# A change to a kernel

A Trainium2 kernel in Tile for eight cores. Each change is traced through the code before it is run; then its result is given, and at the end why.

## The inputs

From the reference program:

~~~python
kernel_name = 'mk_adaln_d1_jaxref_r8_dc369e'
~~~

The reference program's inputs, by name, type and shape, before any split over the cores:

~~~text
L0_attn_x: bfloat16 [16, 256, 128]
L0_attn_WQ_w: bfloat16 [128, 128]
L0_attn_WQ_b: bfloat16 [128]
L0_attn_WK_w: bfloat16 [128, 128]
L0_attn_WK_b: bfloat16 [128]
L0_attn_WV_w: bfloat16 [128, 128]
L0_attn_WV_b: bfloat16 [128]
L0_attn_Wo_w: bfloat16 [128, 128]
L0_attn_Wo_b: bfloat16 [128]
L0_ffn_router_w: bfloat16 [8, 128]
L0_ffn_w_fc: bfloat16 [8, 128, 512]
L0_ffn_b_fc: bfloat16 [8, 512]
L0_ffn_w_proj: bfloat16 [8, 512, 128]
L0_ffn_b_proj: bfloat16 [8, 128]
L0_c: bfloat16 [16, 128]
L0_wmod: bfloat16 [128, 768]
~~~

## The kernel

This version passes the check below.

~~~python
import numpy as np
from concourse import mybir
F32 = mybir.dt.float32
BF = mybir.dt.bfloat16
U32 = mybir.dt.uint32
I32 = mybir.dt.int32
AF = mybir.ActivationFunctionType
ALU = mybir.AluOpType
CORES = ("core_a", "core_b", "hbm")
def input_shard_spec():
    return {"L0_attn_x": (CORES, None, None), "L0_c": (CORES, None)}
def _consts():
    import ml_dtypes
    rmt = np.zeros((128, 128), np.float32)
    for e in range(128):
        h, d = divmod(e, 8)
        if d < 4:
            rmt[e, h * 8 + d + 4] = 1.0
        else:
            rmt[e, h * 8 + d - 4] = -1.0
    freq = 1.0 / 10000.0 ** (2.0 * np.arange(4, dtype=np.float32) / 8)
    ang = np.arange(256, dtype=np.float32)[:, None] * freq[None, :].astype(np.float32)
    cos, sin = np.cos(ang), np.sin(ang)
    d = np.arange(128) % 4
    bfc = np.concatenate([np.eye(128, dtype=np.float32), rmt, cos.T[d], sin.T[d]], 1).astype(ml_dtypes.bfloat16)
    head_in_tile = (np.arange(128) % 32) // 8
    hm = (head_in_tile[:, None] == np.arange(4)[None, :]).astype(np.float32)
    iota8 = np.tile(np.arange(8, dtype=np.float32)[None, :], (128, 2))
    f = np.concatenate([hm, iota8], 1).astype(np.float32)
    return np.ascontiguousarray(bfc), np.ascontiguousarray(f)
def kernel(tc, ins, outs):
    nc = tc.nc
    cb_np, cf_np = _consts()
    cb_d = nc.inline_tensor(cb_np, name="constb")
    cf_d = nc.inline_tensor(cf_np, name="constf")
    SPLIT = (0, 1, 2)
    JOINT = (3, 4, 5, 6, 7)
    with (
        tc.sbuf_pool(name="c", bufs=1) as cp,
        tc.sbuf_pool(name="w", bufs=2) as wp,
        tc.psum_pool(name="pm", bufs=1) as pm,
        tc.psum_pool(name="po", bufs=1) as po,
        tc.manual_schedule(),
    ):
        nc.scalar.preload_act_table_set("natural_log_exp_and_others")
        epst = cp.tile([128, 1], F32, name="epst")
        nc.vector.memset(epst[:], 1e-5)
        x = cp.tile([128, 2, 2, 128], BF, name="x")
        xv = ins["L0_attn_x"].rearrange("b (p i) c -> p b (i c)", i=2)
        xd = x[:].rearrange("p b i c -> p b (i c)")
        xn = cp.tile([128, 2, 2, 128], BF, name="xn")
        xnv = ins["L0_attn_x"].rearrange("b (i p) c -> b p i c", p=128)
        ct = cp.tile([2, 128], BF, name="ct")
        cbt = cp.tile([128, 768], BF, name="cbt")
        wmod = cp.tile([128, 768], BF, name="wmod")
        wqk = cp.tile([128, 2, 128], BF, name="wqk")
        bqk2 = cp.tile([2, 128], BF, name="bqk2")
        bvo2 = cp.tile([2, 128], BF, name="bvo2")
        cft = cp.tile([128, 20], F32, name="cft")
        wv = cp.tile([128, 128], BF, name="wv")
        wo = cp.tile([128, 128], BF, name="wo")
        rw = cp.tile([8, 128], BF, name="rw")
        bfr = cp.tile([32, 128], BF, name="bfr")
        bpj = cp.tile([8, 128], BF, name="bpj")
        wfc = cp.tile([128, 8, 512], BF, name="wfc")
        wpj = cp.tile([128, 8, 4, 128], BF, name="wpj")
        nc.gpsimd.dma_start(out=wmod[:], in_=ins["L0_wmod"][:, :])
        nc.sync.dma_start(out=ct[:], in_=ins["L0_c"][:, :])
        nc.sync.dma_start(out=xn[:, 0], in_=xnv[0])
        nc.sync.dma_start(out=cbt[:], in_=cb_d[:])
        nc.sync.dma_start(out=wqk[:, 1, :], in_=ins["L0_attn_WK_w"][:, :])
        nc.sync.dma_start(out=wqk[:, 0, :], in_=ins["L0_attn_WQ_w"][:, :])
        nc.sync.dma_start(out=xn[:, 1], in_=xnv[1])
        nc.sync.dma_start(out=cft[:], in_=cf_d[:])
        nc.sync.dma_start(out=wv[:], in_=ins["L0_attn_WV_w"][:, :])
        nc.sync.dma_start(out=wo[:], in_=ins["L0_attn_Wo_w"][:, :])
        for i, n in enumerate(("V", "o")):
            nc.sync.dma_start(out=bvo2[i : i + 1, :], in_=ins[f"L0_attn_W{n}_b"][:].unsqueeze(0))
        nc.sync.dma_start(out=xd, in_=xv)
        nc.sync.dma_start(out=rw[:], in_=ins["L0_ffn_router_w"][:, :])
        nc.sync.dma_start(out=bfr[:], in_=ins["L0_ffn_b_fc"].rearrange("e (k p) -> (e k) p", p=128))
        nc.sync.dma_start(out=bpj[:], in_=ins["L0_ffn_b_proj"][:, :])
        for h in range(2):
            nc.sync.dma_start(out=wfc[:, 4 * h : 4 * h + 4, :], in_=ins["L0_ffn_w_fc"][4 * h : 4 * h + 4].rearrange("e c h -> c e h"))
            nc.sync.dma_start(
                out=wpj[:, 4 * h : 4 * h + 4, :, :],
                in_=ins["L0_ffn_w_proj"][4 * h : 4 * h + 4].rearrange("e (k p) c -> p e k c", p=128),
            )
        rmt = cbt[:, 128:256]
        cosT = cbt[:, 256:512]
        sinT = cbt[:, 512:768]
        hm = cft[:, 0:4]
        iota8 = cft[:, 4:12]
        ones = cp.tile([128, 128], BF, name="ones")
        nc.vector.memset(ones[:], 1.0)
        idt = cp.tile([128, 128], BF, name="idt")
        nc.gpsimd.affine_select(
            out=idt[:], in_=ones[:], pattern=[[1, 128]], base=0, channel_multiplier=-1, compare_op=ALU.is_equal, fill=0.0
        )
        ident = idt[:]
        for i, n in enumerate(("Q", "K")):
            nc.gpsimd.dma_start(out=bqk2[i : i + 1, :], in_=ins[f"L0_attn_W{n}_b"][:].unsqueeze(0))
        zero = cp.tile([128, 288], BF, name="zero")
        vaug = cp.tile([128, 4, 16, 9], BF, name="vaug")
        nc.vector.memset(zero[:], 0.0)
        nc.vector.memset(vaug[:], 1.0)
        def layernorm(src, z):
            st = wp.tile([128, 2, 6], F32, name="st")
            mv = wp.tile([128, 2, 2], F32, name="mv")
            y = wp.tile([128, 2], F32, name="lny")
            v = wp.tile([128, 2], F32, name="lnv")
            t = wp.tile([128, 2], F32, name="lnt")
            for i in range(2):
                nc.vector.bn_stats(out=st[:, i, :], in_=src[:, i, :])
            yield
            for i in range(2):
                nc.vector.bn_aggr(out=mv[:, i, :], in_=st[:, i, :])
            nc.vector.tensor_scalar(out=v[:], in0=mv[:, :, 1], scalar1=1e-5, scalar2=None, op0=ALU.add)
            yield
            nc.vector.tensor_scalar(
                out=y[:].bitcast(I32), in0=v[:].bitcast(I32), scalar1=-0.5, scalar2=float(0x5F3759DF), op0=ALU.mult, op1=ALU.add
            )
            yield
            for _ in range(2):
                nc.vector.tensor_tensor(out=t[:], in0=y[:], in1=y[:], op=ALU.mult)
                yield
                nc.vector.scalar_tensor_tensor(out=t[:], in0=t[:], scalar=-0.5, in1=v[:], op0=ALU.mult, op1=ALU.mult)
                yield
                nc.vector.scalar_tensor_tensor(out=y[:], in0=t[:], scalar=1.5, in1=y[:], op0=ALU.add, op1=ALU.mult)
                yield
            for i in range(2):
                nc.vector.tensor_scalar(
                    out=z[:, i, :], in0=src[:, i, :], scalar1=mv[:, i, 0:1], scalar2=y[:, i : i + 1], op0=ALU.subtract, op1=ALU.mult
                )
        def run(g, n=None):
            k = 0
            for _ in g:
                k += 1
                if k == n:
                    return
        pp_ctx = tc.psum_pool(name="pp", bufs=1)
        pp = pp_ctx.__enter__()
        def stats(src):
            st = wp.tile([128, 2, 6], F32, name="st")
            mv = wp.tile([128, 2, 2], F32, name="mv")
            y = wp.tile([128, 2], F32, name="lny")
            for i in range(2):
                nc.vector.bn_stats(out=st[:, i, :], in_=src[:, i, :])
            yield mv, y
            for i in range(2):
                nc.vector.bn_aggr(out=mv[:, i, :], in_=st[:, i, :])
            yield
            nc.scalar.activation(y[:], mv[:, :, 1], AF.Ln, bias=epst[:])
            nc.scalar.activation(y[:], y[:], AF.Exp, scale=-0.5)
            yield
        def normalize(src, z, i, mv, y):
            nc.vector.tensor_scalar(
                out=z[:, i, :], in0=src[:, i, :], scalar1=mv[:, i, 0:1], scalar2=y[:, i : i + 1], op0=ALU.subtract, op1=ALU.mult
            )
        z0 = wp.tile([128, 2, 128], BF, name="z")
        z1 = wp.tile([128, 2, 128], BF, name="z")
        sg = cp.tile([128, 4, 2], F32, name="sg")
        sil = cp.tile([128, 2, 2], F32, name="sil")
        sp = cp.tile([128, 3, 2], BF, name="sp")
        mod = cp.tile([128, 6, 2], F32, name="mod")
        mod1 = cp.tile([128, 2, 2], F32, name="mod1")
        wqkT = cp.tile([128, 2, 256], BF, name="wqkT")
        bcol = cp.tile([128, 4], BF, name="bcol")
        bqk = cp.tile([128, 4], F32, name="bqk")
        hT = cp.tile([128, 2, 256], BF, name="hT")
        qm = cp.tile([128, 2, 4, 256], BF, name="qm")
        kT = cp.tile([128, 2, 256], BF, name="kT")
        wvT = cp.tile([128, 128], BF, name="wvT")
        pz = [pp.tile([128, 128], BF, name=f"pz{i}") for i in range(2)]
        pqk = pp.tile([128, 2, 256], F32, name="pqk")
        pmod = pp.tile([128, 6, 2], F32, name="pmod")
        pk = pp.tile([128, 2, 256], F32, name="pk")
        pq = pp.tile([128, 2, 256], F32, name="pq")
        def modmm(js):
            for j in js:
                for t in range(3):
                    nc.tensor.matmul(pmod[:, j, :], lhsT=wmod[:, j * 128 : (j + 1) * 128], rhs=sp[:, t, :], start=(t == 0), stop=(t == 2))
        pt = pm.tile([128, 2], BF, name="pA", tag="A")
        nc.tensor.transpose(pt[:], ct[:], ident[0:2, 0:2])
        nc.vector.tensor_scalar(out=sg[:, 0, :], in0=pt[:], scalar1=-1.0, scalar2=80.0, op0=ALU.mult, op1=ALU.min)
        nc.scalar.activation(sg[:, 1, :], sg[:, 0, :], AF.Exp)
        g0 = stats(xn[:, 0])
        s0 = next(g0)
        nc.vector.tensor_scalar(out=sg[:, 2, :], in0=sg[:, 1, :], scalar1=1.0, scalar2=None, op0=ALU.add)
        next(g0)
        nc.vector.reciprocal(sg[:, 3, :], sg[:, 2, :])
        next(g0)
        nc.vector.tensor_tensor(out=sil[:, 0, :], in0=sg[:, 3, :], in1=pt[:], op=ALU.mult)
        nc.vector.tensor_copy(sp[:, 0, :], sil[:, 0, :])
        nc.vector.tensor_tensor(out=sil[:, 1, :], in0=sil[:, 0, :], in1=sp[:, 0, :], op=ALU.subtract)
        normalize(xn[:, 0], z0, 0, *s0)
        nc.vector.tensor_copy(sp[:, 1, :], sil[:, 1, :])
        normalize(xn[:, 0], z0, 1, *s0)
        nc.vector.tensor_tensor(out=sp[:, 2, :], in0=sil[:, 1, :], in1=sp[:, 1, :], op=ALU.subtract)
        for w in (1, 0):
            nc.tensor.matmul(pqk[:, w, :], lhsT=wqk[:, w, :], rhs=cbt[:, 0:256], start=True, stop=True)
        nc.scalar.copy(wqkT[:, 1, :], pqk[:, 1, :])
        pbc = pm.tile([128, 2], BF, name="pA", tag="A")
        nc.tensor.transpose(pbc[:], bqk2[:], ident[0:2, 0:2])
        modmm((1, 0))
        for i in range(2):
            nc.tensor.transpose(pz[i][:], z0[:, i, :], ident)
        modmm((2, 5, 3, 4))
        nc.scalar.activation(mod[:, 0:2, :], pmod[:, 0:2, :], AF.Copy)
        nc.vector.tensor_scalar(out=mod1[:, 0, :], in0=pmod[:, 1, :], scalar1=1.0, scalar2=None, op0=ALU.add)
        nc.scalar.copy(bcol[:, 0:2], pbc[:])
        nc.scalar.activation(hT[:, 0, 128:256], pz[1][:], AF.Identity, scale=mod1[:, 0, 0:1], bias=mod[:, 0, 0:1])
        nc.vector.tensor_scalar(out=hT[:, 0, 0:128], in0=pz[0][:], scalar1=mod1[:, 0, 0:1], scalar2=mod[:, 0, 0:1], op0=ALU.mult, op1=ALU.add)
        nc.scalar.copy(wqkT[:, 0, :], pqk[:, 0, :])
        nc.scalar.activation(mod[:, 2:6, :], pmod[:, 2:6, :], AF.Copy)
        gsg = cp.tile([128, 2, 2], F32, name="gsg")
        gv = cp.tile([128, 3, 2], F32, name="gv")
        dg = cp.tile([128, 6, 128], BF, name="dg")
        bvf = cp.tile([128, 2], F32, name="bvf")
        graw = mod[:].rearrange("p (a b) t -> p a b t", b=3)[:, :, 2, :]
        nc.gpsimd.tensor_scalar(out=gsg[:], in0=graw, scalar1=0.0, scalar2=2.0, op0=ALU.is_ge, op1=ALU.mult)
        nc.gpsimd.tensor_scalar(out=gsg[:], in0=gsg[:], scalar1=-1.0, scalar2=None, op0=ALU.add)
        nc.gpsimd.tensor_tensor(out=gv[:, 0:2, :], in0=graw, in1=gsg[:], op=ALU.mult)
        nc.gpsimd.tensor_scalar(out=gv[:, 0:2, :], in0=gv[:, 0:2, :], scalar1=0.25, scalar2=None, op0=ALU.max)
        nc.gpsimd.tensor_tensor(out=gv[:, 0:2, :], in0=gv[:, 0:2, :], in1=gsg[:], op=ALU.mult)
        g1 = stats(xn[:, 1])
        s1 = next(g1)
        next(g1)
        pbr = pm.tile([128, 8], F32, name="pA", tag="A")
        nc.tensor.matmul(pbr[:, 0:2], lhsT=ident, rhs=bcol[:, 0:2], start=True, stop=True)
        nc.tensor.matmul(pbr[:, 2:4], lhsT=rmt, rhs=bcol[:, 0:2], start=True, stop=True)
        nc.scalar.copy(bqk[:], pbr[:, 0:4])
        for r in range(2):
            nc.tensor.matmul(pk[:, r, :], lhsT=wqkT[:, 1, 128 * r : 128 * r + 128], rhs=hT[:, 0, :], start=True, stop=True)
        for r in range(2):
            nc.tensor.matmul(pq[:, r, :], lhsT=wqkT[:, 0, 128 * r : 128 * r + 128], rhs=hT[:, 0, :], start=True, stop=True)
        next(g1)
        pwv = pm.tile([128, 130], BF, name="pA", tag="A")
        nc.tensor.transpose(pwv[:, 0:128], wv[:], ident)
        nc.tensor.transpose(pwv[:, 128:130], bvo2[:], ident[0:2, 0:2])
        nc.scalar.copy(wvT[:], pwv[:, 0:128])
        nc.scalar.copy(bvf[:], pwv[:, 128:130])
        t1 = wp.tile([128, 256], BF, name="t1")
        t2 = wp.tile([128, 256], BF, name="t2")
        nc.vector.scalar_tensor_tensor(out=t1[:], in0=pk[:, 0, :], scalar=bqk[:, 1:2], in1=cosT, op0=ALU.add, op1=ALU.mult)
        nc.vector.scalar_tensor_tensor(out=t2[:], in0=pk[:, 1, :], scalar=bqk[:, 3:4], in1=sinT, op0=ALU.add, op1=ALU.mult)
        nc.gpsimd.tensor_tensor(out=kT[:, 0, :], in0=t1[:], in1=t2[:], op=ALU.add)
        nc.gpsimd.tensor_tensor(out=gv[:, 2, :], in0=gv[:, 0, :], in1=bvf[:, 1:2].broadcast_to([128, 2]), op=ALU.mult)
        nc.gpsimd.affine_select(
            out=dg[:], in_=gv[:].rearrange("p a b -> p (a b)").unsqueeze(2).broadcast_to([128, 6, 128]), pattern=[[0, 6], [1, 128]],
            base=0, channel_multiplier=-1, compare_op=ALU.is_equal, fill=0.0,
        )
        q2 = wp.tile([128, 2, 256], BF, name="q2")
        for r in range(2):
            nc.scalar.activation(q2[:, r, :], pq[:, r, :], AF.Identity, bias=bqk[:, 2 * r : 2 * r + 1])
        pv = pm.tile([128, 2, 128], F32, name="pA", tag="A")
        for i in range(2):
            nc.tensor.matmul(pv[:, i, :], lhsT=hT[:, 0, 128 * i : 128 * i + 128], rhs=wvT[:], start=True, stop=True)
        t1 = wp.tile([128, 256], BF, name="t1")
        t2 = wp.tile([128, 256], BF, name="t2")
        t3 = wp.tile([128, 256], BF, name="t3")
        nc.vector.tensor_tensor(out=t1[:], in0=q2[:, 0, :], in1=cosT, op=ALU.mult)
        nc.vector.tensor_tensor(out=t2[:], in0=q2[:, 1, :], in1=sinT, op=ALU.mult)
        nc.vector.tensor_tensor(out=t3[:], in0=t1[:], in1=t2[:], op=ALU.add)
        def qmask(b, t, i):
            nc.vector.tensor_scalar(out=qm[:, b, i, :], in0=t[:], scalar1=hm[:, i : i + 1], scalar2=None, op0=ALU.mult)
        qmask(0, t3, 0)
        nc.scalar.copy(vaug[:, 0:2, :, 0:8], pv[:].rearrange("p i (h d) -> p i h d", d=8))
        for i in range(2):
            normalize(xn[:, 1], z1, i, *s1)
        qmask(0, t3, 1)
        pp_ctx.__exit__(None, None, None)
        pb_ctx = tc.psum_pool(name="pb", bufs=3)
        pb = pb_ctx.__enter__()
        woT = cp.tile([128, 2, 128], BF, name="woT")
        xb = cp.tile([128, 2, 2, 128], F32, name="xb")
        gbB = cp.tile([128, 2, 128], F32, name="gbB")
        rwT = cp.tile([128, 8], BF, name="rwT")
        bfc = cp.tile([128, 32], F32, name="bfc")
        def prep_rows():
            pbo = pm.tile([128, 40], BF, name="pA", tag="A")
            nc.tensor.transpose(pbo[:, 0:8], rw[:], ident[0:8, 0:8])
            nc.tensor.transpose(pbo[:, 8:40], bfr[:], ident[0:32, 0:32])
            nc.vector.tensor_copy(rwT[:], pbo[:, 0:8])
            nc.vector.tensor_copy(bfc[:], pbo[:, 8:40])
        def pre1_h():
            p = pm.tile([128, 2, 128], BF, name="pA", tag="A")
            for i in range(2):
                nc.tensor.transpose(p[:, i, :], z1[:, i, :], ident)
            nc.vector.tensor_scalar(
                out=hT[:, 1, :].rearrange("c (i p) -> c i p", i=2), in0=p[:], scalar1=mod1[:, 0, 1:2], scalar2=mod[:, 0, 1:2],
                op0=ALU.mult, op1=ALU.add,
            )
        t4 = cp.tile([128, 256], BF, name="t4")
        def pre1_qk(w):
            b = 1
            ps = pm.tile([128, 2, 256], F32, name="pA", tag="A")
            for r in range(2):
                nc.tensor.matmul(ps[:, r, :], lhsT=wqkT[:, w, 128 * r : 128 * r + 128], rhs=hT[:, 1, :], start=True, stop=True)
            t1 = wp.tile([128, 256], BF, name="t1")
            t2 = wp.tile([128, 256], BF, name="t2")
            nc.vector.scalar_tensor_tensor(out=t1[:], in0=ps[:, 0, :], scalar=bqk[:, w : w + 1], in1=cosT, op0=ALU.add, op1=ALU.mult)
            nc.vector.scalar_tensor_tensor(out=t2[:], in0=ps[:, 1, :], scalar=bqk[:, 2 + w : 3 + w], in1=sinT, op0=ALU.add, op1=ALU.mult)
            nc.vector.tensor_tensor(out=(kT[:, 1, :] if w == 1 else t4[:]), in0=t1[:], in1=t2[:], op=ALU.add)
            if w == 0:
                qmask(1, t4, 0)
        def pre1_v():
            pv = pm.tile([128, 2, 128], F32, name="pA", tag="A")
            for i in range(2):
                nc.tensor.matmul(pv[:, i, :], lhsT=hT[:, 1, 128 * i : 128 * i + 128], rhs=wvT[:], start=True, stop=True)
            nc.vector.tensor_copy(vaug[:, 2:4, :, 0:8], pv[:].rearrange("p i (h d) -> p i h d", d=8))
        def prep_wo():
            p = pm.tile([128, 4, 128], F32, name="pA", tag="A")
            nc.tensor.matmul(p[:, 0:2, :], lhsT=wo[:], rhs=dg[:, 0:2, :], start=True, stop=True)
            nc.tensor.matmul(p[:, 2:4, :], lhsT=ones[:], rhs=dg[:, 4:6, :], start=True, stop=True)
            nc.vector.tensor_copy(woT[:], p[:, 0:2, :])
            for b in range(2):
                nc.vector.tensor_tensor(out=xb[:, b], in0=p[:, 2 + b, :].unsqueeze(1).broadcast_to([128, 2, 128]), in1=x[:, b], op=ALU.add)
            nc.vector.tensor_scalar(out=mod1[:, 1, :], in0=mod[:, 4, :], scalar1=1.0, scalar2=None, op0=ALU.add)
        def prep_gb():
            p = po.tile([128, 2, 128], F32, name="pg", tag="M")
            nc.tensor.matmul(p[:], lhsT=ones[:], rhs=dg[:, 2:4, :], start=True, stop=True)
            nc.vector.tensor_copy(gbB[:], p[:])
        x1 = cp.tile([128, 4, 128], F32, name="x1")
        h2T = cp.tile([128, 4, 128], BF, name="h2T")
        comb = cp.tile([128, 4, 8], F32, name="comb")
        acc = cp.tile([128, 4, 128], F32, name="acc")
        def mid(b, o):
            bs = slice(2 * b, 2 * b + 2)
            rc = wp.tile([128, 2, 16], F32, name="rc")
            nc.vector.reciprocal(rc[:], o[:, :, :, 8])
            yield
            on = wp.tile([128, 2, 16, 8], BF, name="on")
            nc.vector.tensor_tensor(
                out=on[:], in0=o[:, :, :, 0:8], in1=rc[:].unsqueeze(3).broadcast_to([128, 2, 16, 8]), op=ALU.mult,
            )
            yield
            p = po.tile([128, 2, 128], BF, name="pA", tag="M")
            for i in range(2):
                nc.tensor.transpose(p[:, i, :], on[:, i].rearrange("p h d -> p (h d)"), ident)
            oT = wp.tile([128, 256], BF, name="oT")
            nc.vector.tensor_scalar(
                out=oT[:].rearrange("p (i q) -> p i q", i=2), in0=p[:], scalar1=bvf[:, 0:1], scalar2=None, op0=ALU.add
            )
            yield
            py = po.tile([128, 2, 128], F32, name="pA", tag="M")
            for i in range(2):
                nc.tensor.matmul(py[:, i, :], lhsT=oT[:, i:256:2], rhs=woT[:, b, :], start=True, stop=True)
            x1b = x1[:, bs, :]
            nc.vector.tensor_tensor(out=x1b, in0=py[:], in1=xb[:, b], op=ALU.add)
            z = wp.tile([128, 2, 128], BF, name="z")
            for _ in layernorm(x1b, z):
                yield
            yield
            p = po.tile([128, 2, 128], BF, name="pA", tag="M")
            for i in range(2):
                nc.tensor.transpose(p[:, i, :], z[:, i, :], ident)
            yield
            nc.vector.tensor_scalar(
                out=h2T[:, bs, :], in0=p[:], scalar1=mod1[:, 1, b : b + 1], scalar2=mod[:, 3, b : b + 1], op0=ALU.mult, op1=ALU.add
            )
            yield
        def route(b):
            bs = slice(2 * b, 2 * b + 2)
            pl = pm.tile([128, 2, 8], F32, name="pA", tag="A")
            for i in range(2):
                nc.tensor.matmul(pl[:, i, :], lhsT=h2T[:, 2 * b + i, :], rhs=rwT[:], start=True, stop=True)
            m8 = wp.tile([128, 2, 8], F32, name="m8")
            ix = wp.tile([128, 2, 8], U32, name="ix")
            ixf = wp.tile([128, 2, 8], F32, name="ixf")
            gg = wp.tile([128, 2, 2], F32, name="gg")
            df = wp.tile([128, 2, 2], F32, name="df")
            lg = wp.tile([128, 2, 8], F32, name="lg")
            tg = wp.tile([128, 2, 2], F32, name="tg")
            c2 = wp.tile([128, 2, 2, 8], F32, name="c2")
            cbb = wp.tile([128, 2, 8], BF, name="cbb")
            nc.vector.tensor_copy(lg[:], pl[:])
            yield
            for i in range(2):
                nc.vector.max(m8[:, i, :], lg[:, i, :])
            yield
            nc.vector.tensor_tensor(out=df[:, :, 0], in0=m8[:, :, 0], in1=m8[:, :, 1], op=ALU.subtract)
            nc.vector.tensor_tensor(out=df[:, :, 1], in0=m8[:, :, 1], in1=m8[:, :, 0], op=ALU.subtract)
            yield
            nc.scalar.activation(tg[:], df[:], AF.Tanh, scale=0.5)
            for i in range(2):
                nc.vector.max_index(ix[:, i, :], m8[:, i, :], lg[:, i, :])
            yield
            nc.vector.tensor_copy(ixf[:], ix[:])
            yield
            nc.vector.tensor_tensor(
                out=c2[:], in0=iota8.unsqueeze(1).unsqueeze(1).broadcast_to([128, 2, 2, 8]),
                in1=ixf[:, :, 0:2].unsqueeze(3).broadcast_to([128, 2, 2, 8]), op=ALU.is_equal,
            )
            nc.vector.tensor_scalar(out=gg[:], in0=tg[:], scalar1=0.5, scalar2=0.5, op0=ALU.mult, op1=ALU.add)
            yield
            nc.vector.tensor_tensor(out=c2[:], in0=c2[:], in1=gg[:].unsqueeze(3).broadcast_to([128, 2, 2, 8]), op=ALU.mult)
            yield
            nc.vector.tensor_tensor(out=comb[:, bs, :], in0=c2[:, :, 0, :], in1=c2[:, :, 1, :], op=ALU.add)
            nc.gpsimd.tensor_copy(cbb[:], comb[:, bs, :])
            yield
            pc = pm.tile([8, 2, 128], BF, name="pA", tag="A")
            for i in range(2):
                nc.tensor.transpose(pc[:, i, :], cbb[:, i, :], ident)
            cT8 = wp.tile([8, 2, 128], BF, name="cT8")
            nc.vector.tensor_copy(cT8[:], pc[:])
            yield
            pa = pm.tile([128, 2, 128], F32, name="pA", tag="A")
            for i in range(2):
                nc.tensor.matmul(pa[:, i, :], lhsT=cT8[:, i, :], rhs=bpj[:], start=True, stop=True)
            nc.vector.tensor_copy(acc[:, bs, :], pa[:])
        SC = 1.0 / np.sqrt(8.0).item()
        os_ = {}
        pts = {}
        def scores(g):
            b, i = g // 4, g % 4
            s = [pb.tile([128, 2, 512], F32, name="s", tag="S") for _ in range(2)]
            for j in range(4):
                rows = slice(32 * j, 32 * j + 32)
                nc.tensor.matmul(
                    s[j // 2][:, j % 2, 0:384].rearrange("p (g q) -> p g q", q=128)[:, 0:3:2, :], lhsT=kT[rows, b, 0:128],
                    rhs=qm[rows, b, i, :].rearrange("p (g q) -> p g q", q=128), start=True, stop=False,
                )
            for j in range(4):
                rows = slice(32 * j, 32 * j + 32)
                nc.tensor.matmul(s[j // 2][:, j % 2, 128:256], lhsT=kT[rows, b, 128:256], rhs=qm[rows, b, i, 128:256], start=False, stop=True)
            return s
        def softmax(n, s):
            pT = wp.tile([128, 2, 3, 128], BF, name="pT", bufs=4)
            nc.scalar.activation(pT[:], s[:, :, 0:384].rearrange("p j (g q) -> p j g q", q=128), AF.Exp, scale=SC)
            nc.gpsimd.affine_select(
                out=pT[:, :, 0:2, :], in_=pT[:, :, 0:2, :], pattern=[[0, 2], [0, 2], [1, 128]], base=0, channel_multiplier=-1,
                compare_op=ALU.is_ge, fill=0.0,
            )
            pts[n] = pT
        def pv_mm(n):
            b, i, jp = n // 8, (n % 8) // 2, n % 2
            if n % 8 == 0:
                os_[b] = (po if b == 0 else pm).tile([128, 2, 16, 9], F32, name="o", tag="M" if b == 0 else "A")
                nc.tensor.matmul(
                    os_[b][:].rearrange("p i h d -> p (i h d)"), lhsT=ones[:], rhs=zero[:], start=True, stop=False, skip_group_check=True
                )
            o, pT = os_[b], pts.pop(n)
            for jj in range(2):
                h = 4 * (2 * jp + jj) + i
                for qt, g, kt in ((1, 2, 0), (0, 0, 0), (1, 1, 1)):
                    nc.tensor.matmul(
                        o[:, qt, h, :], lhsT=pT[:, jj, g, :], rhs=vaug[:, 2 * b + kt, h, :], start=False, stop=(g == 1), skip_group_check=True
                    )
        def step(g):
            next(g, None)
        s_next = scores(0)
        pre1_h()
        qmask(0, t3, 2)
        qmask(0, t3, 3)
        m0 = None
        for g in range(8):
            s_cur = s_next
            softmax(2 * g, s_cur[0])
            softmax(2 * g + 1, s_cur[1])
            if g == 7:
                nc.scalar.preload_act_table_set("gelu_apprx_tanh_and_others")
            if g + 1 < 8:
                s_next = scores(g + 1)
            if g:
                pv_mm(2 * g - 1)
            if g == 4:
                m0 = mid(0, os_[0])
                run(m0, 2)
            elif g == 5:
                run(m0, 1)
            pv_mm(2 * g)
            if g == 0:
                pre1_qk(1)
            elif g == 1:
                pre1_qk(0)
                prep_rows()
            elif g == 2:
                pre1_v()
                for i in range(1, 4):
                    qmask(1, t4, i)
            elif g == 3:
                prep_wo()
            elif g == 5:
                run(m0, 8)
            elif g == 6:
                run(m0, 2)
        pb_ctx.__exit__(None, None, None)
        pf_ctx = tc.psum_pool(name="pf", bufs=2)
        pb = pf_ctx.__enter__()
        py_ctx = tc.psum_pool(name="py", bufs=2)
        pyp = py_ctx.__enter__()
        units = [(e, 0, 2) for e in SPLIT] + [(e, 0, 4) for e in JOINT] + [(e, 2, 2) for e in SPLIT]
        def fc(u, half):
            e, t0, nt = units[u]
            n = nt * 128
            rhs = h2T[:, t0 : t0 + nt, :].rearrange("c t p -> c (t p)")
            per = 1024 // n
            f = pb.tile([128, per, n], F32, name="f", tag="S")
            for k in range(per):
                kk = per * half + k
                nc.tensor.matmul(f[:, k, :], lhsT=wfc[:, e, 128 * kk : 128 * kk + 128], rhs=rhs, start=True, stop=True)
            return f
        def halves(u):
            return units[u][2] // 2
        gs_ = {}
        def gelu(u, half, f):
            e, t0, nt = units[u]
            n = nt * 128
            per = 1024 // n
            if half == 0:
                gs_[u] = wp.tile([128, 4, n], BF, name=f"g{nt}", bufs=2)
            for k in range(per):
                kk = per * half + k
                nc.scalar.activation(gs_[u][:, kk, :], f[:, k, :], AF.Gelu_apprx_tanh, bias=bfc[:, 4 * e + kk : 4 * e + kk + 1])
        def proj(u):
            e, t0, nt = units[u]
            g = gs_.pop(u)
            py = pyp.tile([128, nt, 128], F32, name="y", tag="Y")
            for i in range(nt):
                for k in range(4):
                    nc.tensor.matmul(py[:, i, :], lhsT=g[:, k, 128 * i : 128 * i + 128], rhs=wpj[:, e, k, :], start=(k == 0), stop=(k == 3))
            for i in range(nt):
                t = t0 + i
                nc.vector.scalar_tensor_tensor(
                    out=acc[:, t, :], in0=py[:, i, :], scalar=comb[:, t, e : e + 1], in1=acc[:, t, :], op0=ALU.mult, op1=ALU.add
                )
        pid = nc.sync.partition_id()
        ov = outs[0].rearrange("(r b) (p i) c -> b p r (i c)", r=8, i=2)
        def send(b):
            bs = slice(2 * b, 2 * b + 2)
            mine = cp.tile([128, 2, 128], BF, name=f"mine{b}")
            every = cp.tile([128, 8, 256], BF, name=f"every{b}")
            tmp = cp.tile([128, 2, 128], F32, name=f"tmp{b}")
            nc.vector.tensor_tensor(
                out=tmp[:], in0=acc[:, bs, :], in1=gbB[:, b, :].unsqueeze(1).broadcast_to([128, 2, 128]), op=ALU.mult
            )
            nc.vector.tensor_tensor(out=mine[:], in0=tmp[:], in1=x1[:, bs, :], op=ALU.add)
            with tc.collective(replica_groups=[list(range(8))], shared_outs=[every[:]], sems=1) as cc:
                (recv,) = cc.sems
                inc = cc.remote_dma_broadcast_einops(
                    every[:], mine[:].rearrange("p i c -> p (i c)"), remote_sem=recv, repeat="R p f -> S p R f"
                )
                cc.wait_inc(recv, inc, acquire=[every[:]])
            with tc.If(pid == 0):
                nc.sync.dma_start(out=ov[b], in_=every[:])
        flow = [(u, hf) for u in range(len(units)) for hf in range(halves(u))]
        fs = {}
        pv_mm(15)
        m1 = mid(1, os_[1])
        r0, r1 = route(0), route(1)
        run(m0, 1)
        run(m1, 1)
        run(m0, 1)
        run(m1, 1)
        fs[0] = fc(*flow[0])
        run(m1, 1)
        fs[1] = fc(*flow[1])
        run(m1, 1)
        step(r0)
        for n in range(8):
            run(m1, 1)
            if n in (2, 4):
                step(r0)
        for k, (u, hf) in enumerate(flow):
            gelu(u, hf, fs.pop(k))
            if k + 2 < len(flow) and k != 1:
                fs[k + 2] = fc(*flow[k + 2])
            if k == 0:
                run(r0, 5)
                run(m1)
                run(r0)
            elif k == 1:
                fs[k + 2] = fc(*flow[k + 2])
                prep_gb()
                run(r1, 3)
            elif k == 2:
                run(r1)
            if hf == 0 and u > 0:
                proj(u - 1)
                if u == len(SPLIT) + len(JOINT):
                    send(0)
        proj(len(units) - 1)
        send(1)
        py_ctx.__exit__(None, None, None)
        pf_ctx.__exit__(None, None, None)
~~~

## The check

Each version is built for the chip and then run in the instruction-level simulator with its race detector on. The run must end, and the outputs must be finite and agree with the reference within bounds. A version can fail by a data race, a semaphore race, a deadlock, NaN or inf, wrong values, a read of memory that it has not written, or a refusal by the build. The simulator fills memory that was never written with NaN and refuses most reads of bytes that still belong to an earlier tile. Tile gives a tile its slot at its first write; tiles of one tag take their slots in the order in which the code first writes them, while other ready work may be reordered; a deadlock over slots is found when the kernel is built. The race detector takes semaphore waits and drains, with what follows from them, as order. Queue order serves between TensorE's matmuls and transposes, except in the row-tile case below; on another engine it does not order a compute instruction's write after an earlier compute instruction's read, whatever the distance. It also counts as data races, when nothing orders them, two engines on one PSUM bank and 32-partition quadrant, reads included; two matmuls from different row tiles of one tiling mode into one bank and quadrant; and two Pool instructions in which different Q7 cores both read or both write the same 16 partitions, the cores being counted from each operand's start partition. A wait on an engine's compute instruction covers its earlier compute instructions. Most reads of SBUF or PSUM bytes last written under another tensor's name are refused, padding included.

## Change 1, to the kernel above

~~~diff
--- before.py
+++ after.py
@@ -171,15 +171,18 @@
         qm = cp.tile([128, 2, 4, 256], BF, name="qm")
         kT = cp.tile([128, 2, 256], BF, name="kT")
         wvT = cp.tile([128, 128], BF, name="wvT")
+        rwT = cp.tile([128, 8], BF, name="rwT")
+        bfc = cp.tile([128, 32], F32, name="bfc")
         pz = [pp.tile([128, 128], BF, name=f"pz{i}") for i in range(2)]
         pqk = pp.tile([128, 2, 256], F32, name="pqk")
-        pmod = pp.tile([128, 6, 2], F32, name="pmod")
+        pmod = pp.tile([128, 2, 2], F32, name="pmod")
+        pmod2 = po.tile([128, 4, 2], F32, name="pm2", tag="M")
         pk = pp.tile([128, 2, 256], F32, name="pk")
         pq = pp.tile([128, 2, 256], F32, name="pq")
         def modmm(js):
             for j in js:
                 for t in range(3):
-                    nc.tensor.matmul(pmod[:, j, :], lhsT=wmod[:, j * 128 : (j + 1) * 128], rhs=sp[:, t, :], start=(t == 0), stop=(t == 2))
+                    nc.tensor.matmul((pmod[:, j, :] if j < 2 else pmod2[:, j - 2, :]), lhsT=wmod[:, j * 128 : (j + 1) * 128], rhs=sp[:, t, :], start=(t == 0), stop=(t == 2))
         pt = pm.tile([128, 2], BF, name="pA", tag="A")
         nc.tensor.transpose(pt[:], ct[:], ident[0:2, 0:2])
         nc.vector.tensor_scalar(out=sg[:, 0, :], in0=pt[:], scalar1=-1.0, scalar2=80.0, op0=ALU.mult, op1=ALU.min)
@@ -206,13 +209,13 @@
         for i in range(2):
             nc.tensor.transpose(pz[i][:], z0[:, i, :], ident)
         modmm((2, 5, 3, 4))
-        nc.scalar.activation(mod[:, 0:2, :], pmod[:, 0:2, :], AF.Copy)
+        nc.scalar.activation(mod[:, 0:2, :], pmod[:], AF.Copy)
         nc.vector.tensor_scalar(out=mod1[:, 0, :], in0=pmod[:, 1, :], scalar1=1.0, scalar2=None, op0=ALU.add)
         nc.scalar.copy(bcol[:, 0:2], pbc[:])
         nc.scalar.activation(hT[:, 0, 128:256], pz[1][:], AF.Identity, scale=mod1[:, 0, 0:1], bias=mod[:, 0, 0:1])
         nc.vector.tensor_scalar(out=hT[:, 0, 0:128], in0=pz[0][:], scalar1=mod1[:, 0, 0:1], scalar2=mod[:, 0, 0:1], op0=ALU.mult, op1=ALU.add)
         nc.scalar.copy(wqkT[:, 0, :], pqk[:, 0, :])
-        nc.scalar.activation(mod[:, 2:6, :], pmod[:, 2:6, :], AF.Copy)
+        nc.scalar.activation(mod[:, 2:6, :], pmod2[:], AF.Copy)
         gsg = cp.tile([128, 2, 2], F32, name="gsg")
         gv = cp.tile([128, 3, 2], F32, name="gv")
         dg = cp.tile([128, 6, 128], BF, name="dg")
@@ -234,12 +237,11 @@
             nc.tensor.matmul(pk[:, r, :], lhsT=wqkT[:, 1, 128 * r : 128 * r + 128], rhs=hT[:, 0, :], start=True, stop=True)
         for r in range(2):
             nc.tensor.matmul(pq[:, r, :], lhsT=wqkT[:, 0, 128 * r : 128 * r + 128], rhs=hT[:, 0, :], start=True, stop=True)
-        next(g1)
-        pwv = pm.tile([128, 130], BF, name="pA", tag="A")
+        pwv = pm.tile([128, 170], BF, name="pA", tag="A")
         nc.tensor.transpose(pwv[:, 0:128], wv[:], ident)
         nc.tensor.transpose(pwv[:, 128:130], bvo2[:], ident[0:2, 0:2])
-        nc.scalar.copy(wvT[:], pwv[:, 0:128])
-        nc.scalar.copy(bvf[:], pwv[:, 128:130])
+        nc.tensor.transpose(pwv[:, 130:138], rw[:], ident[0:8, 0:8])
+        nc.tensor.transpose(pwv[:, 138:170], bfr[:], ident[0:32, 0:32])
         t1 = wp.tile([128, 256], BF, name="t1")
         t2 = wp.tile([128, 256], BF, name="t2")
         nc.vector.scalar_tensor_tensor(out=t1[:], in0=pk[:, 0, :], scalar=bqk[:, 1:2], in1=cosT, op0=ALU.add, op1=ALU.mult)
@@ -253,6 +255,11 @@
         q2 = wp.tile([128, 2, 256], BF, name="q2")
         for r in range(2):
             nc.scalar.activation(q2[:, r, :], pq[:, r, :], AF.Identity, bias=bqk[:, 2 * r : 2 * r + 1])
+        nc.scalar.copy(wvT[:], pwv[:, 0:128])
+        nc.scalar.copy(bvf[:], pwv[:, 128:130])
+        nc.scalar.copy(rwT[:], pwv[:, 130:138])
+        nc.scalar.copy(bfc[:], pwv[:, 138:170])
+        next(g1)
         pv = pm.tile([128, 2, 128], F32, name="pA", tag="A")
         for i in range(2):
             nc.tensor.matmul(pv[:, i, :], lhsT=hT[:, 0, 128 * i : 128 * i + 128], rhs=wvT[:], start=True, stop=True)
@@ -275,14 +282,6 @@
         woT = cp.tile([128, 2, 128], BF, name="woT")
         xb = cp.tile([128, 2, 2, 128], F32, name="xb")
         gbB = cp.tile([128, 2, 128], F32, name="gbB")
-        rwT = cp.tile([128, 8], BF, name="rwT")
-        bfc = cp.tile([128, 32], F32, name="bfc")
-        def prep_rows():
-            pbo = pm.tile([128, 40], BF, name="pA", tag="A")
-            nc.tensor.transpose(pbo[:, 0:8], rw[:], ident[0:8, 0:8])
-            nc.tensor.transpose(pbo[:, 8:40], bfr[:], ident[0:32, 0:32])
-            nc.vector.tensor_copy(rwT[:], pbo[:, 0:8])
-            nc.vector.tensor_copy(bfc[:], pbo[:, 8:40])
         def pre1_h():
             p = pm.tile([128, 2, 128], BF, name="pA", tag="A")
             for i in range(2):
@@ -474,7 +473,6 @@
                 pre1_qk(1)
             elif g == 1:
                 pre1_qk(0)
-                prep_rows()
             elif g == 2:
                 pre1_v()
                 for i in range(1, 4):
@@ -486,32 +484,32 @@
             elif g == 6:
                 run(m0, 2)
         pb_ctx.__exit__(None, None, None)
-        pf_ctx = tc.psum_pool(name="pf", bufs=2)
+        pf_ctx = tc.psum_pool(name="pf", bufs=4)
         pb = pf_ctx.__enter__()
         py_ctx = tc.psum_pool(name="py", bufs=2)
         pyp = py_ctx.__enter__()
         units = [(e, 0, 2) for e in SPLIT] + [(e, 0, 4) for e in JOINT] + [(e, 2, 2) for e in SPLIT]
-        def fc(u, half):
+        def fc(u, q):
             e, t0, nt = units[u]
             n = nt * 128
+            per = 512 // n
             rhs = h2T[:, t0 : t0 + nt, :].rearrange("c t p -> c (t p)")
-            per = 1024 // n
             f = pb.tile([128, per, n], F32, name="f", tag="S")
             for k in range(per):
-                kk = per * half + k
+                kk = per * q + k
                 nc.tensor.matmul(f[:, k, :], lhsT=wfc[:, e, 128 * kk : 128 * kk + 128], rhs=rhs, start=True, stop=True)
             return f
-        def halves(u):
-            return units[u][2] // 2
+        def banks(u):
+            return units[u][2]
         gs_ = {}
-        def gelu(u, half, f):
+        def gelu(u, q, f):
             e, t0, nt = units[u]
             n = nt * 128
-            per = 1024 // n
-            if half == 0:
+            per = 512 // n
+            if q == 0:
                 gs_[u] = wp.tile([128, 4, n], BF, name=f"g{nt}", bufs=2)
             for k in range(per):
-                kk = per * half + k
+                kk = per * q + k
                 nc.scalar.activation(gs_[u][:, kk, :], f[:, k, :], AF.Gelu_apprx_tanh, bias=bfc[:, 4 * e + kk : 4 * e + kk + 1])
         def proj(u):
             e, t0, nt = units[u]
@@ -544,7 +542,8 @@
                 cc.wait_inc(recv, inc, acquire=[every[:]])
             with tc.If(pid == 0):
                 nc.sync.dma_start(out=ov[b], in_=every[:])
-        flow = [(u, hf) for u in range(len(units)) for hf in range(halves(u))]
+        flow = [(u, q) for u in range(len(units)) for q in range(banks(u))]
+        nsp = 2 * len(SPLIT)
         fs = {}
         pv_mm(15)
         m1 = mid(1, os_[1])
@@ -557,30 +556,31 @@
         run(m1, 1)
         fs[1] = fc(*flow[1])
         run(m1, 1)
-        step(r0)
-        for n in range(8):
-            run(m1, 1)
-            if n in (2, 4):
-                step(r0)
-        for k, (u, hf) in enumerate(flow):
-            gelu(u, hf, fs.pop(k))
-            if k + 2 < len(flow) and k != 1:
-                fs[k + 2] = fc(*flow[k + 2])
-            if k == 0:
-                run(r0, 5)
+        fs[2] = fc(*flow[2])
+        fs[3] = fc(*flow[3])
+        run(m1, 8)
+        for k, (u, q) in enumerate(flow):
+            gelu(u, q, fs.pop(k))
+            last = q == banks(u) - 1
+            if k + 4 < nsp or k >= nsp - 4 + 2:
+                if k + 4 < len(flow):
+                    fs[k + 4] = fc(*flow[k + 4])
+            if k == nsp - 4 + 1:
                 run(m1)
-                run(r0)
-            elif k == 1:
-                fs[k + 2] = fc(*flow[k + 2])
-                prep_gb()
-                run(r1, 3)
-            elif k == 2:
-                run(r1)
-            if hf == 0 and u > 0:
-                proj(u - 1)
-                if u == len(SPLIT) + len(JOINT):
+                for kk in (nsp, nsp + 1):
+                    fs[kk] = fc(*flow[kk])
+                run(r0, 4)
+            if last:
+                if u == 1:
+                    run(r0)
+                proj(u)
+                if u == 2:
+                    run(r1, 4)
+                elif u == len(SPLIT):
+                    run(r1)
+                    prep_gb()
+                elif u == len(SPLIT) + len(JOINT) - 1:
                     send(0)
-        proj(len(units) - 1)
         send(1)
         py_ctx.__exit__(None, None, None)
         pf_ctx.__exit__(None, None, None)
~~~

### Trace

1. The diff, in its order.
 - `rwT` and `bfc` move up into the first phase. Pool "c", same shapes.
 - `pmod` shrinks to `[128, 2, 2]`. A new `pmod2` `[128, 4, 2]` F32 goes in pool `po`, tag "M". `modmm` picks between them at j = 2, and the two `mod` copies follow.
 - `pwv` grows to 170 bf16 columns with two more transposes. The `wvT`/`bvf` copies move below `q2`, joined by `rwT`/`bfc` copies. `next(g1)` moves below them.
 - `prep_rows` and its call go.
 - `pf` goes from 2 to 4 buffers of one bank each. `fc`, `gelu` and `banks` are recut to one bank per step.
 - The tail loop is rewritten: prefetch distance 4, `proj(u)` at the last bank of its own unit, and new places for `run(r0)`, `run(m1)`, `run(r1)` and `prep_gb`.

2. PSUM space in the first phase. `pm` has one bank (tag A), `po` one (tag M), and `pp` six: `pz0`, `pz1`, `pqk`, `pmod`, `pk`, `pq`. That is eight of eight. `pmod2` uses the bank tag M already had. Does it collide with `os_[0]`, the next tile of tag M? `os_[0]` is first written in `pv_mm(0)`, long after `nc.scalar.activation(mod[:, 2:6, :], pmod2[:], AF.Copy)`, the only reader, so the slot is free by then. Closed.

3. `pmod` and `pmod2` indices. js (1, 0) write `pmod[:, j, :]`. js (2, 5, 3, 4) write `pmod2[:, j - 2, :]`, that is 0, 3, 1, 2. The copy into `mod[:, 2:6, :]` has shape [128, 4, 2] on both sides. Groups within a bank run one after another, each with three matmuls and its own start, so the bit-clearing that the Trainium skill's PSUM page describes cuts no open group. Closed.

4. `pwv` layout. Columns 0–127 hold `wv`, 128–129 the biases, 130–137 `rw`, 138–169 `bfr`. Byte starts are 0, 256, 260 and 276, all multiples of 4, with even counts, so the two-slot pairing of a bf16 transpose (the same page) stays within each block. 340 bytes fit one bank. `rw` and `bfr` are loaded by DMA at the top. Shapes are legal: [8,128] with `ident[0:8, 0:8]`, and [32,128] with `ident[0:32, 0:32]`. Closed.

5. Moved copies: who writes each destination before its first read?
 - `wvT` is read by the `pv` matmuls, which stand after the copy. Good.
 - `rwT` is read in `route`, `bfc` in `gelu`. Both are much later.
 - `bvf` is written by `nc.scalar.copy(bvf[:], pwv[:, 128:130])`, now after the `q2` loop. Its readers are `mid` (later) and `nc.gpsimd.tensor_tensor(out=gv[:, 2, :], in0=gv[:, 0, :], in1=bvf[:, 1:2].broadcast_to([128, 2]), op=ALU.mult)`.

 Is the GpSimd line before or after the copy? The unchanged lines between the two hunks run: `t1`, `t2`, two `scalar_tensor_tensor`, the `kT` add, the `gv[:, 2, :]` product, `affine_select` into `dg`, then `q2`. The second hunk begins at `q2` and inserts the copies after its loop. So the GpSimd read of `bvf[:, 1:2]` is traced before any write of `bvf`. The tile was created by `cp.tile([128, 2], F32, name="bvf")` and nothing else writes it. Dependencies follow the order of the code, so the later copy becomes a write after this read, not its source. The product takes bytes nobody wrote.

6. Consequence. `gv[:, 2, :]` feeds `dg[:, 4:6, :]`, and from there `xb` and `x1`. Even if the read were let through, NaN would go into `gv[:, 2, :]`. The read itself is the first event.

7. `next(g1)`. It emits Ln and Exp writing `y` of `s1`. The reader is `normalize(xn[:, 1], z1, i, *s1)`, still later. Closed.

8. PSUM in the last phase. `f` is `per * n` = 512 F32, 2048 bytes, one bank. Four of them, two of `py`, and `pm` and `po` make eight. For nt = 2: n = 256, per = 2, banks = 2, kk covers 0–3. For nt = 4: per = 1, banks = 4. Counts agree.

9. Slot flow of tag S. `flow` has 6 + 20 + 6 = 32 entries and `nsp` = 6. Before the loop fs[0..3] are filled. k = 0 adds fs[4], k = 1 adds fs[5], k = 2 adds none, k = 3 adds fs[6] and fs[7], k = 4 adds fs[8], and so on to k = 27, which adds fs[31]. Live tiles never exceed four, and each new one follows the `gelu` that empties its slot. No deadlock shows. fs[6] needs `h2T[:, 0:4]`, and `run(m1)` precedes it at k = 3.

10. Generator counts. `mid` yields 15 times. m0 takes 2 + 1 + 8 + 2 before the tail and then 1 + 1, which completes `h2T[:, 0:2]` before `fc(*flow[0])`. m1 takes 2, 1, 1, 8 = 12, then the remainder at k = 3. `os_[1]` is fully read by m1's second step, before `route` writes tag A. Closed.

11. `proj` against `route`. Who writes `acc` and `comb` before `proj(0)`? At k = 1, (u, q) = (0, 1) and `banks(0)` = 2, so `last` holds. `if u == 1: run(r0)` does not fire and `proj(0)` runs. It reads `scalar=comb[:, t, e : e + 1]` and `in1=acc[:, t, :]` for t = 0, 1. The removed `step(r0)` calls and the old `run(r0, 5)`/`run(r0)` at k = 0 used to precede this. Now the first step of r0 is `run(r0, 4)` at k = 3, and `acc[:, bs, :]` is copied from `pa` only when `run(r0)` finishes at u = 1. So `proj(0)` also reads two tiles with no earlier writer, and route(0) would afterwards overwrite expert 0's contribution. This is a second, independent fault of the same kind.

12. The remaining tail. `run(r1, 4)` comes after `proj(2)` and `run(r1)` after `proj(3)`. But unit 3 covers t = 0..3, so `proj(3)` reads `acc` and `comb` for t = 2, 3. r1's four steps end at the index compare's predecessors; its `comb` and `acc` writes come at the final `run(r1)`, after `proj(3)`. A third instance. `prep_gb` precedes both sends, which is fine.

13. Weighing. Three reads stand ahead of their writers in code order: `bvf` in the first phase, then `acc`/`comb` for batch 0, then for batch 1. All are fixed by the text of the code and do not depend on timing. The earliest is the GpSimd product on `bvf`. The forecast is a read of never-written memory. Reporting as NaN, or as a refusal while building, is less likely.

Verdict before the run: it reads memory that it has not written, or goes out of bounds (chance of passing: 2 in 100).

### Result

The version read memory that it had not written, or went out of bounds.

~~~text
concourse.bass_interp.WorkerFailure: Worker process crashed during simulation: 1 (exit code 1), 2 (exit code 1), 3 (exit code 1), 4 (exit code 1), 5 (exit code 1), 6 (exit code 1), 7 (exit code 1), 8 (exit code 1)
Worker 1 raised RuntimeError: Attempt to read data for sbuf tensor bvf_240 (id: 49) accessed memory that's uninitialized
(The other workers' errors are in this exception's `raised`, and on stderr.)
~~~

## Trying a fix

Step 5 found this: the copy into `bvf`, the message's `bvf_240`, stands below the Pool product that reads `bvf[:, 1:2]`. Its copy must come first. Steps 11 and 12 name the same slip for `acc` and `comb`, so `route(b)` must finish before the first `proj` using batch b.

~~~diff
--- before.py
+++ after.py
@@ -243,4 +243,5 @@
         nc.tensor.transpose(pwv[:, 130:138], rw[:], ident[0:8, 0:8])
         nc.tensor.transpose(pwv[:, 138:170], bfr[:], ident[0:32, 0:32])
+        nc.scalar.copy(bvf[:], pwv[:, 128:130])
         t1 = wp.tile([128, 256], BF, name="t1")
         t2 = wp.tile([128, 256], BF, name="t2")
@@ -257,5 +258,4 @@
             nc.scalar.activation(q2[:, r, :], pq[:, r, :], AF.Identity, bias=bqk[:, 2 * r : 2 * r + 1])
         nc.scalar.copy(wvT[:], pwv[:, 0:128])
-        nc.scalar.copy(bvf[:], pwv[:, 128:130])
         nc.scalar.copy(rwT[:], pwv[:, 130:138])
         nc.scalar.copy(bfc[:], pwv[:, 138:170])
@@ -560,4 +560,5 @@
         fs[3] = fc(*flow[3])
         run(m1, 8)
+        run(r0, 4)
         for k, (u, q) in enumerate(flow):
             gelu(u, q, fs.pop(k))
@@ -570,13 +571,13 @@
                 for kk in (nsp, nsp + 1):
                     fs[kk] = fc(*flow[kk])
-                run(r0, 4)
             if last:
-                if u == 1:
+                if u == 0:
                     run(r0)
+                elif u == len(SPLIT):
+                    run(r1)
                 proj(u)
                 if u == 2:
                     run(r1, 4)
                 elif u == len(SPLIT):
-                    run(r1)
                     prep_gb()
                 elif u == len(SPLIT) + len(JOINT) - 1:
~~~

`bvf` is now written before Pool reads it, and both routes fill `comb` and `acc` before `proj(0)` and `proj(3)`. The first tag A tile of r0 follows m1's two reads of `os_[1]`; r1 starts after `run(m1)` and after r0 ends. PSUM stays at eight banks, with at most four `f` tiles live. A slot deadlock or a hidden race in the recut tail remains possible, but the order and counts favour passing. Chance of passing: 88 in 100.

The patched version passed the check.

The run confirms that the three reordered reads now find their data; it was not run on a chip, and no hunk was tested alone. The patch cures the fault. It gives up part of the change: the `bvf` copy stands again before the `q2` activations in ScalarE's order, and the matmuls of `proj(0)` again follow all those of `route(0)`, and the matmuls of `proj(3)` all those of `route(1)`, in TensorE's order.

## Why change 1 failed

Tile takes dependencies from the order of the code, so a read traced above its only writer waits for no write of that tile, and the later copy becomes a write after that read. The rule on unwritten memory comes from the check's text. Before the change, the `bvf` copy stood above the Pool product, `run(r0)` finished at k = 0 and `run(r1)` at k = 2, ahead of every `proj` that needed them. A chip would be harmed too (not run): whatever bytes `bvf` held would pass through `gv`, `dg` and `xb` into `x1`.

The trace in hindsight. The forecast before the first run was right. Step 5 decided it by placing the product between the `kT` add and the `q2` loop; steps 11 and 12 hold as well.

Recounted: `flow` has 32 entries; `mid` yields 15 times, and m1 takes 12 before the loop; `pwv` uses 340 bytes; the prefetch adds fs[6] and fs[7] at k = 3. All agree with the code.

The failing run settles that the first event is the refused read and not a NaN. It did not reach the reads of steps 11 and 12, which follow from the code alone. The patched version removes all three together, so its pass does not show separately that either of the later two would fail. No step rested on left-out lines.

To carry over. When a copy that fills a tile is moved later in a Tile kernel, look among all the lines between its old and new place, the unchanged ones included, for readers of that tile, on every engine. When a loop's accumulate step is moved earlier, or the code that initialises its accumulator and scalars is moved later, check that this code still precedes the first accumulate.
